# A change to a kernel

A Trainium2 kernel in raw Bass for eight cores. Each change is traced through the code before it is run; then its result is given, and at the end why.

## The inputs

From the reference program:

~~~python
kernel_name = 'mk_seq_preln_d1_jaxref_r8_187753'
_drawn_inputs = setup_inputs
def setup_inputs(seed: int=0):
    np.random.seed(seed)
    _w = jnp.asarray
    def _L0_attn_setup():
        import jax, jax.numpy as jnp
        import numpy as np
        N, L, D_IN, H, HD, D_OUT = (4, 256, 128, 16, 64, 128)
        DIM = H * HD
        key = jax.random.key(seed)
        ks = jax.random.split(key, 5)
        s_in = 1.0 / np.sqrt(D_IN)
        s_d = 1.0 / np.sqrt(DIM)
        return {'data': jax.random.normal(ks[0], (N, L, D_IN), jnp.float32), 'W_qkv': jax.random.uniform(ks[1], (D_IN, 3 * DIM), jnp.float32, -s_in, s_in), 'b_qkv': jax.random.uniform(ks[2], (3 * DIM,), jnp.float32, -s_in, s_in), 'W_out': jax.random.uniform(ks[3], (DIM, D_OUT), jnp.float32, -s_d, s_d), 'b_out': jax.random.uniform(ks[4], (D_OUT,), jnp.float32, -s_d, s_d)}
    _L0_attn_in = _L0_attn_setup()
    def _L0_ffn_setup():
        import jax, jax.numpy as jnp
        import numpy as np
        E = 8
        H = 128
        M = 256
        K = 2
        SE = 1
        BSZ, SEQ = (2, 128)
        W_SCALE = 0.02
        key = jax.random.key(seed)
        ks = jax.random.split(key, 9)
        return {'x': jax.random.normal(ks[0], (BSZ, SEQ, H), jnp.float32), 'gate_w': jax.random.normal(ks[1], (E, H), jnp.float32) * W_SCALE, 'beta': jnp.zeros((E,), jnp.float32), 'gate_proj_w': jax.random.normal(ks[2], (E, H, M), jnp.float32) * W_SCALE, 'up_proj_w': jax.random.normal(ks[3], (E, H, M), jnp.float32) * W_SCALE, 'down_proj_w': jax.random.normal(ks[4], (E, M, H), jnp.float32) * W_SCALE, 'shared_gate_w': jax.random.normal(ks[5], (SE, H, M), jnp.float32) * W_SCALE, 'shared_up_w': jax.random.normal(ks[6], (SE, H, M), jnp.float32) * W_SCALE, 'shared_down_w': jax.random.normal(ks[7], (SE, M, H), jnp.float32) * W_SCALE}
    _L0_ffn_in = _L0_ffn_setup()
    _d = {'L0_attn_data': _L0_attn_in['data'], 'L0_attn_W_qkv': _L0_attn_in['W_qkv'], 'L0_attn_b_qkv': _L0_attn_in['b_qkv'], 'L0_attn_W_out': _L0_attn_in['W_out'], 'L0_attn_b_out': _L0_attn_in['b_out'], 'L0_ffn_gate_w': _L0_ffn_in['gate_w'], 'L0_ffn_beta': _L0_ffn_in['beta'], 'L0_ffn_gate_proj_w': _L0_ffn_in['gate_proj_w'], 'L0_ffn_up_proj_w': _L0_ffn_in['up_proj_w'], 'L0_ffn_down_proj_w': _L0_ffn_in['down_proj_w'], 'L0_ffn_shared_gate_w': _L0_ffn_in['shared_gate_w'], 'L0_ffn_shared_up_w': _L0_ffn_in['shared_up_w'], 'L0_ffn_shared_down_w': _L0_ffn_in['shared_down_w']}
    _x0 = _d['L0_attn_data']
    _d['L0_attn_data'] = jax.random.normal(jax.random.fold_in(jax.random.key(seed), 1), (8, 512, 128), dtype=_x0.dtype)
    del _x0
    return _d
def setup_inputs(seed=0):
    import zlib
    import numpy as np
    out = dict(_drawn_inputs(seed))
    spreads = {'L0_ffn_beta': (0.0, 0.8)}
    factors = {'L0_attn_W_qkv': 3.154,
     'L0_attn_b_out': 3.063,
     'L0_ffn_gate_w': 8.0,
     'L0_ffn_gate_proj_w': 8.0,
     'L0_ffn_up_proj_w': 8.0,
     'L0_ffn_down_proj_w': 8.0,
     'L0_ffn_shared_gate_w': 6.906,
     'L0_ffn_shared_up_w': 6.82,
     'L0_ffn_shared_down_w': 6.831}
    for name, (base, spread) in spreads.items():
        noise = np.random.default_rng([zlib.crc32(name.encode()), seed]).standard_normal(out[name].shape)
        drawn = base * np.exp(spread * noise) if base else spread * noise
        out[name] = jnp.asarray(drawn.astype(out[name].dtype))
    for name, factor in factors.items():
        out[name] = (out[name] * factor).astype(out[name].dtype)
    return out
~~~

## The kernel

This version passes the check below. Parts that the changes do not touch are left out, as marked.

~~~python
from contextlib import ExitStack
import numpy as np
import concourse.bacc as bacc
import concourse.mybir as mybir
from concourse.bass_utils import run_bass_kernel_spmd
F32, F32R, F16, U32 = mybir.dt.float32, mybir.dt.float32r, mybir.dt.float16, mybir.dt.uint32
ALU, ACT, AX = mybir.AluOpType, mybir.ActivationFunctionType, mybir.AxisListType
NCORES = 8
P = 128
L = 512
D = 128
HD = 64
NPAIR = 8
DIM = 2 * HD * NPAIR
KT = L // P
NE, M = 8, 256
MT = M // P
NEXP = NE + 1
WE = 2 * M + MT * D
EPS = 1e-5
SCALE = float(HD) ** -0.5
SHIFT = 32.0
VD = 2 * HD + 1
RAW_SLOTS = 5
def build_program():
# ... lines 26 to 30 left out
    wqk_in = given("wqk", (D, NPAIR, 2, P))
    wv_in = given("wv", (D, DIM))
    wo_in = given("wo", (P, NPAIR, D))
    bias_in = given("bias", (P, 3 * NPAIR + 1))
    gate_in = given("gate", (P, 2 * NE))
# ... lines 36 to 38 left out
    with ctx:
        def sb(name, shape, dt):
            return ctx.enter_context(nc.sbuf_tensor(name, shape, dt))
        def sem(name):
            return ctx.enter_context(nc.semaphore(name))
        def sems(names):
            return [sem(n) for n in names.split()]
# ... lines 46 to 50 left out
        xn = sb("xn", [P, KT, D], F32)
        xT = sb("xT", [P, 2, L], F32R)
        xT_hi, xT_lo = xT[:, 0], xT[:, 1]
        yT = sb("yT", [P, L], F32)
        raw = sb("raw", [P, 2 * DIM + DIM + NPAIR * D], F32)
        raw_qk = raw[:, 0:2 * DIM].rearrange("p (r s d) -> p r s d", r=NPAIR, s=2)
        raw_v = raw[:, 2 * DIM:3 * DIM]
        raw_wo = raw[:, 3 * DIM:].rearrange("p (r d) -> p r d", r=NPAIR)
        raw_exp = [raw[:, i * WE:(i + 1) * WE] for i in range(RAW_SLOTS)]
        wqk = sb("wqk_s", [P, NPAIR, 2, 2, P], F32R)
        wv = sb("wv_s", [P, 2, DIM], F32R)
        wo = sb("wo_s", [P, NPAIR, 2, D], F32R)
        w_exp = sb("w_exp", [P, NEXP, 2, WE], F32R)
        qk = sb("qk", [P, 2, 2, 4, L], F32R)
        q1, q2, k1, k2 = (qk[:, :, :, j] for j in range(4))
        nat = sb("nat", [P, 2, 4, L], F32R)
        oT = sb("oT", [P, 2, L], F32R)
        v_hl = sb("v_hl", [P, KT, 2 * NPAIR, VD], F16)
        prob = sb("prob", [P, 2, 2, KT, L], F16)
        e32 = sb("e32", [P, 2, 2 * L], F32)
        k_first = e32[:, 1, 0:L]
        o_sb = sb("o_sb", [P, KT, P], F32)
        m_row = sb("m_row", [KT, 2, P], F32R)
        mx = sb("mx", [P, 2, KT], F32)
        rec = sb("rec", [P, KT], F32)
        ident = sb("ident", [P, P], F32)
        bias = sb("bias_s", [P, 3 * NPAIR + 1], F32)
        eps = sb("eps", [P, 1], F32)
        stats = sb("stats", [P, KT, 6], F32)
        mv = sb("mv", [P, KT, 2], F32)
        logvar = sb("logvar", [P, KT], F32)
        rstd = sb("rstd", [P, KT], F32)
        gate = sb("gate_s", [P, 2 * NE], F32)
        gsp = sb("gsp", [P, 2, NE], F32R)
        iota8 = sb("iota8", [P, NE], F32)
        route = sb("route", [P, 6, KT, NE], F32)
# ... lines 87 to 95 stand in the diff
        prob32 = prob[:, :, :, :, :].rearrange("p a b c d -> p (a b c d)").bitcast(F32)
# ... lines 97 to 104 stand in the diff
        o_bank, x_bank = bank("o_bank"), bank("x_bank")
        quarter = [b[:, s * L:(s + 1) * L] for b in s_bank for s in range(2)]
        qk_bank = (qv_bank, k_bank)
        H = L // 2
        HALF = [slice(j * H, (j + 1) * H) for j in range(2)]
        HT = KT // 2
# ... lines 111 to 117 stand in the diff
        s_v, s_vh, s_vl, s_ones, s_k2 = sems("v_done v_hi v_lo v_ones k2_ones")
        s_q, s_k, s_kf, s_ot, s_y, s_mt = sems("q_done k_done k_first ot_done y_done mt_done")
        s_mm, s_sm, s_pv, s_exp = sems("max_mm scores_done pv_done exp_done")
        s_qh, s_kh, s_oh, s_mr = sems("q_hi k_hi o_hi mrow")
        s_ql, s_kl, s_ol, s_mx, s_on, s_rec, s_ya, s_pl, s_pd = sems("q_lo k_lo o_lo maxed o_norm o_rec y_acc p_lo p_lo_vector")
        s_put = [sems(f"put_even{h} put_odd{h}") for h in range(2)]
# ... lines 124 to 130 stand in the diff
        m_g, m_u, m_silu, m_sc, m_h, m_hh, m_hl, m_pl, m_dn = sems("g_done u_done silu scaled h_done h_hi h_lo h_lo_pool down_done")
        m_end = sem("last_down_done")
        s_o, s_out = sems("out_done out_put")
        PUT = 3 * 16
        def split3(pe, out_ap, sta_hi, sta_lo, mov_hi, mov_lo, start=True, stop=True):
            pe.matmul(out_ap, sta_hi, mov_hi, start=start, stop=False)
            pe.matmul(out_ap, sta_hi, mov_lo, start=False, stop=False)
            return pe.matmul(out_ap, sta_lo, mov_hi, start=False, stop=stop)
        x2_bank = (qv_bank, x_bank)
        xT_bank = (o_bank, quarter[1], quarter[1], o_bank)
        def ln_tiles(g):
            for i in range(HT):
                t = (g % 2) * HT + i
                yield t, (xn[:, t, :] if g < 2 else x2_bank[g % 2][:, i * D:(i + 1) * D])
        def ln_stats(dve, g):
            for t, src in ln_tiles(g):
                dve.bn_stats(stats[:, t, :], src).then_inc(s_stat, 1)
        def ln_aggr(dve, g):
# ... lines 149 to 151 left out
        def ln_rstd(act, g):
            ts = slice((g % 2) * HT, (g % 2 + 1) * HT)
            act.wait_ge(s_mv, HT * (g + 1))
            act.activation(logvar[:, ts], mv[:, ts, 1], ACT.Ln, bias=eps[:, 0:1]).then_inc(s_lv, 1)
            act.wait_ge(s_lv, g + 1)
            act.activation(rstd[:, ts], logvar[:, ts], ACT.Exp, scale=-0.5).then_inc(s_rstd, 1)
        def ln_norm(dve, g):
            dve.wait_ge(s_rstd, g + 1)
            for t, src in ln_tiles(g):
                dve.tensor_scalar(xn[:, t, :], src, mv[:, t, 0:1], rstd[:, t:t + 1],
                                  ALU.subtract, ALU.mult).then_inc(s_xn, 1)
        def ln_transpose(pe, g):
            for i, (t, _) in enumerate(ln_tiles(g)):
                pe.wait_ge(s_xn, HT * g + i + 1)
                last = pe.transpose(xT_bank[g][:, i * P:(i + 1) * P], xn[:, t, :], ident[:, :])
            last.then_inc(s_tr, 1)
        def xT_high(act, g):
            act.wait_ge(s_tr, g + 1)
            act.activation(xT_hi[:, HALF[g % 2]], xT_bank[g][:, 0:H], ACT.Copy).then_inc(s_xh, 1)
        def xT_low(dve, g):
            dve.wait_ge(s_xh, g + 1)
            dve.tensor_tensor(xT_lo[:, HALF[g % 2]], xT_bank[g][:, 0:H],
                              xT_hi[:, HALF[g % 2]].bitcast(F32), ALU.subtract).then_inc(s_xl, 1)
        FIRST, SECOND = 2, 4
# ... lines 176 to 183 stand in the diff
            act.activation(hi, src, ACT.Copy).then_inc(s_whi, 1)
        def weight_lo(eng, n):
            hi, lo, src = w_parts[n]
            eng.wait_ge(s_whi, n + 1)
            eng.tensor_tensor(lo, src, hi.bitcast(F32), ALU.subtract).then_inc(s_wsp, 1)
        def expert_hi(act, n):
            act.wait_ge(s_er[n % RAW_SLOTS], 16 * (n // RAW_SLOTS + 1))
            act.activation(w_exp[:, n, 0], raw_exp[n % RAW_SLOTS], ACT.Copy).then_inc(s_eh, 1)
        def expert_lo(eng, n, part=slice(0, WE)):
            eng.wait_ge(s_eh, n + 1)
            return eng.tensor_tensor(w_exp[:, n, 1, part], raw_exp[n % RAW_SLOTS][:, part],
# ... lines 195 to 201 stand in the diff
        VCHUNKS, VFIRST, VH, VT = 8, 2, 4, 2
        def v_chunk(i):
            heads, tiles = (i // 2) * VH, (i % 2) * VT
            return slice(heads, heads + VH), slice(tiles, tiles + VT)
        def v_bank(i):
            return o_bank if i == 0 else qv_bank
        def v_bank4(i):
            return v_bank(i)[:, :].rearrange("p (t h d) -> p t h d", t=VT, d=HD)
        def v_at(i, part):
            hs, ts = v_chunk(i)
            return v_hl[:, ts, hs, (slice(0, HD), slice(HD + 1, VD))[part]]
        def max_at(u, h, t):
            if u == 0:
                return (quarter, (o_bank, x_bank, quarter[2], quarter[3]))[h][t]
            if u == 1:
                return ((k_bank, x_bank, o_bank, k_bank), (o_bank, x_bank, qv_bank, x_bank))[h][t]
            if u == 2 and h == 0:
                return (k_bank, x_bank)[t % 2]
            return ((k_bank, qv_bank, x_bank, k_bank), (x_bank, qv_bank, k_bank, k_bank) if u < LAST else (qv_bank, k_bank) * 2)[h][t]
        def mt_at(u, h):
            if u == 0:
                return (quarter[0], x_bank)[h][0:HD + 1, :]
            return (x_bank, x_bank if u == 1 else k_bank)[h][0:KT, 0:P]
        def piece(i):
            return i // 2, i % 2
        LOW_VECTOR = [4 * LAST - 1, 4 * LAST, 4 * LAST + 3]
        def wait_low(eng, n):
            if n in LOW_VECTOR:
                eng.wait_ge(s_pd, LOW_VECTOR.index(n) + 1)
            else:
                eng.wait_ge(s_pl, n + 1 - sum(m < n for m in LOW_VECTOR))
        tail_o_bank = (o_bank, k_bank, o_bank, quarter[2])
        tail_ot_bank = (quarter[0], k_bank)
        def keep_warm(pe, bank, times):
            for _ in range(times):
# ... lines 237 to 243 stand in the diff
            cols = slice(hs.start * HD, hs.stop * HD)
            for j in range(VT):
                t = slice((ts.start + j) * P, (ts.start + j + 1) * P)
                last = split3(pe, v_bank(i)[:, j * VH * HD:(j + 1) * VH * HD], xT_hi[:, t], xT_lo[:, t],
                              wv[:, 0, cols], wv[:, 1, cols])
            last.then_inc(s_v, 1)
        def pe_max(pe, u, h, t):
            ts, hs = slice(t * P, (t + 1) * P), slice(h * HD, (h + 1) * HD)
            pe.wait_ge(s_qh, u + 1)
            pe.wait_ge(s_kh, u + 1)
            pe.matmul(max_at(u, h, t)[:, :], nat[hs, u % 2, 0, ts], nat[hs, u % 2, 2, :],
                      start=True, stop=True).then_inc(s_mm, 1)
        def max_out(u, h, t):
            return mx[:, h, t:t + 1] if u > 0 else o_sb[:, t, HD + h:HD + h + 1]
        def pe_mt(pe, u, h):
            pe.wait_ge(s_mx, 8 * u + 4 * h + 4)
            if u > 0:
                pe.transpose(mt_at(u, h), mx[:, h, :], ident[:, :]).then_inc(s_mt, 1)
                return
            for t in range(KT):
                last = pe.transpose(mt_at(u, h)[:, t * P:(t + 1) * P], o_sb[:, t, h:h + HD + 1], ident[:, :])
            last.then_inc(s_mt, 1)
        def pe_scores(pe, u, i):
# ... lines 267 to 270 left out
            R = HD + 1
            tiles, qs = (range(HT * half, HT * (half + 1)), slice(0, L)) if u < LAST else (range(KT), HALF[half])
            for at, t in enumerate(tiles):
                ts = slice(t * P, (t + 1) * P)
# ... lines 275 to 279 left out
        def pe_pv(pe, u, h, qs, bank=o_bank, first=0):
            for q in qs:
                dst = bank[:, (q - first) * (HD + 1):(q - first + 1) * (HD + 1)]
                for t in range(KT):
                    hi = prob[:, 0, h, t, q * P:(q + 1) * P]
                    lo = prob[:, 1, h, t, q * P:(q + 1) * P]
                    v = v_hl[:, t, 2 * u + h, :]
                    pe.matmul(dst, hi, v[:, 0:HD + 1], start=(t == 0), stop=False)
                    pe.matmul(dst[:, 0:HD], hi, v[:, HD + 1:], start=False, stop=False)
                    last = pe.matmul(dst, lo, v[:, 0:HD + 1], start=False, stop=(t == KT - 1))
            return last
        def pe_pv_first(pe, u, h):
            for i in range(2):
                wait_low(pe, 4 * u + 2 * h + i)
            if (u, h) != (LAST - 1, 1):
                wait(pe, s_on, 2 * u + h)
        def ot_bank(u):
            return x_bank if u < LAST - 1 else qv_bank
        def pe_ot(pe, u):
            pe.wait_ge(s_on, 2 * u + 2)
            for t in range(KT):
                last = pe.transpose(ot_bank(u)[:, t * P:(t + 1) * P], o_sb[:, t, :], ident[:, :])
# ... lines 302 to 308 stand in the diff
            pe.wait_ge(s_kl, 2)
            pe.wait_ge(s_mr, 2)
            pe_max(pe, v, 0, 0)
            pe_max(pe, v, 0, 1)
            pe.wait_ge(s_vl, 1)
            pe_max(pe, v, 0, 2)
            pe_scores(pe, u, 2)
            pe.wait_ge(s_mx, g + 1)
            pe_max(pe, v, 0, 3)
            pe.wait_ge(s_mx, g + 3)
            pe_max(pe, v, 1, 0)
            pe_scores(pe, u, 3)
            pe_mt(pe, v, 0)
            pe_qk(pe, u + 2, 1)
            pe.wait_ge(s_mr, 2 * v + 1)
            pe_max(pe, v, 1, 1)
            pe.wait_ge(s_vl, VFIRST)
# ... lines 326 to 335 left out
            pe.wait_ge(s_kl, v + 2)
# ... lines 337 to 349 left out
        def pe_unit(pe, u):
            v, g = u + 1, 8 * (u + 1)
            if u > 1:
                pe_scores(pe, u, 1)
                pe.wait_ge(s_mr, 2 * v)
                if u <= VCHUNKS - VFIRST:
# ... lines 356 to 383 left out
            pe.wait_ge(s_kl, u + 3)
# ... lines 385 to 389 left out
            if VFIRST + u < VCHUNKS:
# ... lines 391 to 424 left out
        def pe_tail_ot(pe, j):
# ... lines 426 to 428 left out
            for i in range(HT):
                last = pe.transpose(tail_ot_bank[j][:, i * P:(i + 1) * P], o_sb[:, j * HT + i, :], ident[:, :])
            last.then_inc(s_ot, 1)
        def pe_tail_x2(pe, j):
            pe.wait_ge(s_oc, j + 1)
            for i in range(HT):
                ts = slice((j * HT + i) * P, (j * HT + i + 1) * P)
                dst = x2_bank[j][:, i * D:(i + 1) * D]
                last = pe.matmul(dst, o_chan[:, ts], raw_wo[:, LAST], start=False, stop=(i == HT - 1))
            last.then_inc(s_x2, 1)
        def pe_tail(pe):
# ... lines 440 to 456 left out
            for t in range(KT):
                pe.matmul(x2_bank[t // HT][:, (t % HT) * D:(t % HT + 1) * D], yT[:, t * P:(t + 1) * P], ident[:, :],
# ... lines 459 to 468 left out
        def act_hi(act, u, s):
# ... lines 470 to 473 left out
            act.activation(nat[:, u % 2, 2 * s], qk_bank[s][:, :], ACT.Identity,
                           bias=bias[:, s * NPAIR + u:s * NPAIR + u + 1]).then_inc((s_qh, s_kh)[s], 1)
        def act_vh(act, i):
            act.wait_ge(s_v, i + 1)
# ... lines 478 to 494 left out
        def p_low(eng, u, i):
            eng.wait_ge(s_exp, 4 * u + i + 1)
            lows = s_pd if 4 * u + i in LOW_VECTOR else s_pl
            eng.tensor_tensor(prob_at(u, i, 1), by_tile(u, e32[:, i % 2, :]), prob_at(u, i, 0), ALU.subtract).then_inc(lows, 1)
        def act_oh(act, u):
            act.wait_ge(s_ot, u + 1)
            wait(act, s_y, u)
            act.activation(oT[:, 0], ot_bank(u)[:, :], ACT.Identity,
                           bias=bias[:, 2 * NPAIR + u:2 * NPAIR + u + 1]).then_inc(s_oh, 1)
        def act_oc(act, j):
            act.wait_ge(s_ot, LAST + j + 1)
            act.wait_ge(s_el, RAW_SLOTS)
            act.activation(o_chan[:, HALF[j]], tail_ot_bank[j][:, 0:H], ACT.Identity,
                           bias=bias[:, 2 * NPAIR + LAST:2 * NPAIR + LAST + 1]).then_inc(s_oc, 1)
        def dve_ol(dve, u):
            dve.wait_ge(s_oh, u + 1)
            dve.scalar_tensor_tensor(out=oT[:, 1], in0=ot_bank(u)[:, :], scalar=bias[:, 2 * NPAIR + u:2 * NPAIR + u + 1],
                                     in1=oT[:, 0].bitcast(F32), op0=ALU.add, op1=ALU.subtract).then_inc(s_ol, 1)
        def dve_lo(dve, u, s):
            dve.wait_ge((s_qh, s_kh)[s], u + 1)
            dve.scalar_tensor_tensor(out=nat[:, u % 2, 2 * s + 1], in0=qk_bank[s][:, :],
                                     scalar=bias[:, s * NPAIR + u:s * NPAIR + u + 1],
                                     in1=nat[:, u % 2, 2 * s].bitcast(F32), op0=ALU.add,
                                     op1=ALU.subtract).then_inc((s_ql, s_kl)[s], 1)
        def dve_vl(dve, i):
            dve.wait_ge(s_vh, i + 1)
            dve.tensor_tensor(v_at(i, 1), v_bank4(i), v_at(i, 0), ALU.subtract).then_inc(s_vl, 1)
# ... lines 522 to 526 left out
        def dve_mr(dve, u, h):
            dve.wait_ge(s_mt, 2 * u + h + 1)
            wait(dve, s_mp[h], 16 * (u - 1))
            row, src = (m_row[:, h, :], mt_at(u, h)) if u > 0 else (q2[HD:HD + 1, 0, h], mt_at(u, h)[HD:HD + 1, :])
            dve.tensor_scalar(row, src, -1.0, SHIFT, ALU.mult, ALU.add).then_inc(s_mr, 1)
        def dve_norm(dve, u, h, src, ts, n):
            dve.wait_ge(s_pv, n + 1)
            wait(dve, s_on, n)
            o3 = src.rearrange("p (q d) -> p q d", d=HD + 1)
            tiles = ts.stop - ts.start
            dve.reciprocal(rec[:, ts].unsqueeze(2), o3[:, :, HD:HD + 1]).then_inc(s_rec, 1)
            dve.wait_ge(s_rec, n + 1)
            wait(dve, s_ot, u)
            dve.tensor_tensor(o_sb[:, ts, h * HD:(h + 1) * HD], o3[:, :, 0:HD],
                              rec[:, ts].unsqueeze(2).to_broadcast([P, tiles, HD]), ALU.mult).then_inc(s_on, 1)
        def dve_norm_head(dve, u, h, bank=o_bank):
            dve_norm(dve, u, h, bank[:, 0:KT * (HD + 1)], slice(0, KT), 2 * u + h)
        def dve_ya(dve, u):
            dve.wait_ge(s_y, u + 1)
            if u == 0:
                dve.wait_ge(s_xt, 16)
                dve.scalar_tensor_tensor(out=yT[:, :], in0=x_bank[:, :], scalar=bias[:, 3 * NPAIR:], in1=yT[:, :],
                                         op0=ALU.add, op1=ALU.add).then_inc(s_ya, 1)
                return
            dve.wait_ge(s_ya, u)
            dve.tensor_tensor(yT[:, :], x_bank[:, :], yT[:, :], ALU.add).then_inc(s_ya, 1)
        def dve_unit_first(dve):
# ... lines 554 to 561 left out
            dve_lo(dve, u + 2, 1)
            dve_mr(dve, v, 1)
            dve_lo(dve, u + 2, 0)
            dve_norm_head(dve, u, 0)
        def dve_unit(dve, u):
# ... lines 567 to 575 left out
            if nxt2:
                for s in range(2):
                    dve_lo(dve, u + 2, s)
# ... lines 579 to 589 left out
            if VFIRST + u < VCHUNKS:
                dve_vl(dve, VFIRST + u)
        def dve_tail_norm(dve, h, j):
            dve_norm(dve, LAST, h, tail_o_bank[2 * h + j][:, 0:HT * (HD + 1)], slice(j * HT, (j + 1) * HT), 2 * LAST + 2 * h + j)
        def dve_tail(dve):
            p_low(dve, LAST, 0)
            dve_norm_head(dve, LAST - 1, 1, k_bank)
            dve_ya(dve, LAST - 2)
            dve_tail_norm(dve, 0, 0)
            dve_ol(dve, LAST - 1)
            dve_tail_norm(dve, 0, 1)
            p_low(dve, LAST, 3)
            dve_tail_norm(dve, 1, 0)
            dve_ya(dve, LAST - 1)
            dve_tail_norm(dve, 1, 1)
            for j in range(2):
                dve.wait_ge(s_x2, j + 1)
                ln_stats(dve, 2 + j)
                ln_aggr(dve, 2 + j)
            for j in range(2):
# ... lines 610 to 624 stand in the diff
            sp.wait_ge(s_mr, 2 * u + h + 1)
            sp.dma_start(q2[HD:HD + 1, u % 2, h, :].bitcast(F32), m_row[:, h, :].bitcast(F32)).then_inc(s_mp[h], 16)
# ... lines 627 to 633 stand in the diff
                ts = slice(t * P, (t + 1) * P)
                last = split3(pe, k_bank[:, t * NE:(t + 1) * NE], xT_hi[:, ts], xT_lo[:, ts], gsp[:, 0, :], gsp[:, 1, :])
            return last
        def bcast(pe, n):
            pe.wait_ge(s_sel, 2)
            pe.wait_ge(s_cx, 1)
            wait(pe, m_cr, n - 1)
            pe.matmul(c_bank[:, :], sel[:, n - 1], cT, start=True, stop=True).then_inc(m_cb, 1)
        def wait_split(pe, n):
            if n in LATE:
                pe.wait_ge(s_ev, 2 * (LATE.index(n) + 1))
            else:
                pe.wait_ge(s_el, n + 1)
        def up_gate(pe, n, k, cols=slice(0, L)):
            g = slice(k * P, (k + 1) * P)
            wait(pe, m_silu, MT * (n - 1) + k + 1)
            return split3(pe, g_bank[k][:, cols], w_exp[:, n, 0, g], w_exp[:, n, 1, g], xT_hi[:, cols], xT_lo[:, cols])
        def up_value(pe, n, k, cols=slice(0, L)):
            u = slice(M + k * P, M + (k + 1) * P)
            wait(pe, m_h, MT * (n - 1) + k + 1)
            return split3(pe, u_bank[k][:, cols], w_exp[:, n, 0, u], w_exp[:, n, 1, u], xT_hi[:, cols], xT_lo[:, cols])
        def up(pe, n):
            wait_split(pe, n)
            if n == NEXP - 1:
                for k in range(MT):
                    up_gate(pe, n, k).then_inc(m_g, 1)
                for k in range(MT):
                    up_value(pe, n, k).then_inc(m_u, 1)
                return
            for k in range(MT):
# ... lines 664 to 673 stand in the diff
                up_value(pe, n, k).then_inc(m_u, 1)
        def down_half(pe, n, k, bank, cols, start, stop):
            hs, d = h_sp[:, n % 2], slice(2 * M + k * D, 2 * M + (k + 1) * D)
            wait_h_low(pe, n, k)
            pe.matmul(bank[:, cols], w_exp[:, n, 0, d], hs[:, 0, k, cols], start=start, stop=False)
            pe.matmul(bank[:, cols], w_exp[:, n, 0, d], hs[:, 1, k, cols], start=False, stop=False)
            return pe.matmul(bank[:, cols], w_exp[:, n, 1, d], hs[:, 0, k, cols], start=False, stop=stop)
        def down(pe, n):
            if n < NEXP - 1:
                for k in range(MT):
                    last = down_half(pe, n, k, y_bank, slice(0, L), False, n == NEXP - 2 and k == MT - 1)
                last.then_inc(m_dn, 1)
            else:
                pe.wait_ge(m_cr, NEXP - 1)
                for k in range(MT - 1):
                    for j in range(2):
                        down_half(pe, n, k, end_bank[j], HALF[j], k == 0, False)
                for j in range(2):
# ... lines 692 to 695 left out
            act.activation(h_sp[:, n % 2, 0, k], hf[:, n % 2, k], ACT.Copy).then_inc(m_hh, 1)
        LOW_POOL = (NEXP - 2, MT - 1)
        def h_low(eng, n, k):
            eng.wait_ge(m_hh, MT * n + k + 1)
            hs = h_sp[:, n % 2]
            lows = m_pl if (n, k) == LOW_POOL else m_hl
            eng.tensor_tensor(hs[:, 1, k], hf[:, n % 2, k], hs[:, 0, k].bitcast(F32), ALU.subtract).then_inc(lows, 1)
        def wait_h_low(eng, n, k):
            if (n, k) == LOW_POOL:
                eng.wait_ge(m_pl, 1)
            else:
                wait(eng, m_hl, MT * n + k + 1 - ((n, k) > LOW_POOL))
        EARLY = LAST - 1
        LATE = range(EARLY, NEXP)
        with nc.Block() as block:
            @block.sync
            def _(sp):
                for j in range(2):
# ... lines 714 to 729 stand in the diff
                        put_m(sp, u + 1, 1)
                    if u + 2 < NPAIR:
                        put(sp, u + 2, 0)
                        put(sp, u + 2, 1)
                    if u > 0:
                        put_m(sp, u + 1, 1)
                    if u < 2:
                        for n in ((0,), range(1, RAW_SLOTS))[u]:
                            load_expert(sp, n)
                    elif u - 2 + RAW_SLOTS < NEXP:
                        load_expert(sp, u - 2 + RAW_SLOTS)
                for j in range(2):
                    sp.wait_ge(s_o, j + 1)
                    sp.dma_start(out_t[:, HALF[j]], o_out[:, HALF[j]]).then_inc(s_out, 16)
                sp.wait_ge(s_out, 32)
            @block.gpsimd
            def _(pool):
                pool.memset(ident[:, :], 0.0).then_inc(s_cst, 1)
                pool.wait_ge(s_cst, 1)
                pool.affine_select(out=ident[:, :], in_=ident[:, :], compare_op=ALU.not_equal, fill=1.0,
                                   base=0, pattern=[[-1, P]], channel_multiplier=1).then_inc(s_cst, 1)
                pool.memset(o_sb[:, :, 0:HD + 2], 0.0).then_inc(s_oz, 1)
                pool.memset(v_hl[:, :, :, HD:HD + 1], 1.0).then_inc(s_ones, 1)
# ... lines 753 to 786 stand in the diff
                pool.wait_ge(s_osp, 1)
                pool.tensor_tensor(oT[:, 1], o_chan, oT[:, 0].bitcast(F32), ALU.subtract).then_inc(s_osp, 1)
                for n in range(1, NEXP - 1):
                    pool.wait_ge(m_cr, n)
                    for k in range(MT):
                        pool.wait_ge(m_silu, MT * n + k + 1)
                        wait(pool, m_h, MT * (n - 1) + k + 1)
                        pool.tensor_tensor(sc[:, k], sl[:, k], cb[:, n % 2], ALU.mult).then_inc(m_sc, 1)
                h_low(pool, *LOW_POOL)
            @block.vector
            def _(dve):
                dve.memset(eps[:, :], EPS).then_inc(s_eps, 1)
                dve.memset(k2[HD:HD + 1].bitcast(F32), 1.0).then_inc(s_k2, 1)
                dve.wait_ge(s_x[0], 16)
                ln_stats(dve, 0)
                ln_aggr(dve, 0)
                dve.wait_ge(s_x[1], 16)
                ln_stats(dve, 1)
                ln_aggr(dve, 1)
                ln_norm(dve, 0)
                ln_norm(dve, 1)
                xT_low(dve, 0)
                xT_low(dve, 1)
                dve.wait_ge(s_bias, 16)
                dve_lo(dve, 0, 0)
                dve.wait_ge(s_oz, 1)
                for t in range(KT):
                    dve_max(dve, 0, 0, t)
                dve_max(dve, 0, 1, 0)
                dve_mr(dve, 0, 0)
# ... lines 817 to 824 stand in the diff
                    dve_unit(dve, u)
                dve_tail(dve)
                steps = [0]
                def step(ins):
                    ins.then_inc(s_rt, 1)
                    steps[0] += 1
                    return steps[0]
                def by_expert(t):
                    return t.unsqueeze(1).to_broadcast([P, KT, NE])
                dve.wait_ge(s_gs, 3)
                dve.wait_ge(s_sg, 1)
                n = step(dve.tensor_tensor(zb, lg_bank, by_expert(gate[:, NE:]), ALU.add))
                dve.wait_ge(s_rt, n)
                for t in range(KT):
                    n = step(dve.max(top[:, t, :], zb[:, t, :]))
                dve.wait_ge(s_rt, n)
                for t in range(KT):
                    n = step(dve.max_index(idx[:, t, :], top[:, t, :], zb[:, t, :]))
                plus = step(dve.tensor_scalar(sig, sig, 1.0, None, ALU.add))
                dve.wait_ge(s_rt, n)
                n = step(dve.tensor_copy(tmp, idx[:, :, :]))
                dve.wait_ge(s_rt, plus)
                inverse = step(dve.reciprocal(cw, sig))
                dve.wait_ge(s_rt, n)
                n = step(dve.tensor_tensor(both[:, :, :, :], iota8[:, :].unsqueeze(1).unsqueeze(1).to_broadcast([P, KT, 2, NE]),
                                           tmp[:, :, 0:2].unsqueeze(3).to_broadcast([P, KT, 2, NE]), ALU.is_equal))
                dve.wait_ge(s_rt, n)
                n = step(dve.tensor_tensor(mask, both[:, :, 0, :], both[:, :, 1, :], ALU.add))
# ... lines 853 to 859 stand in the diff
                router_steps.append(n)
                for n in range(NEXP):
                    for k in range(MT):
                        dve.wait_ge(m_u, MT * n + k + 1)
                        weighted = 0 < n < NEXP - 1
                        dve.wait_ge(m_sc, MT * (n - 1) + k + 1) if weighted else dve.wait_ge(m_silu, MT * n + k + 1)
                        wait_h_low(dve, n - 2, k)
                        dve.tensor_tensor(hf[:, n % 2, k], u_bank[k], (sc if weighted else sl)[:, k], ALU.mult).then_inc(m_h, 1)
                    if n == 0:
                        dve.wait_ge(s_ct, 1)
                        dve.tensor_copy(cT, ct_bank).then_inc(s_cx, 1)
                    h_low(dve, n, 0)
                    if 1 <= n <= 2 * len(LATE):
                        part = slice((n - 1) % 2 * (WE // 2), ((n - 1) % 2 + 1) * (WE // 2))
                        expert_lo(dve, LATE[(n - 1) // 2], part).then_inc(s_ev, 1)
                    if (n, 1) != LOW_POOL:
                        h_low(dve, n, 1)
                dve.wait_ge(m_dn, NEXP - 1)
                dve.tensor_tensor(yT[:, :], y_bank[:, :], yT[:, :], ALU.add).then_inc(s_ya, 1)
# ... lines 879 to 881 left out
                    dve.wait_ge(m_end, j + 1)
                    dve.tensor_tensor(o_out[:, HALF[j]], end_bank[j][:, HALF[j]], cb[:, (NEXP - 1) % 2, HALF[j]], ALU.mult).then_inc(s_wt, 1)
                for j in range(2):
                    dve.wait_ge(s_wt, j + 1)
                    dve.tensor_tensor(o_out[:, HALF[j]], o_out[:, HALF[j]], yT[:, HALF[j]], ALU.add).then_inc(s_o, 1)
            @block.scalar
            def _(act):
                act.preload_act_table_set("natural_log_exp_and_others")
                act.wait_ge(s_eps, 1)
                for g in range(2):
                    ln_rstd(act, g)
                weight_hi(act, 0)
                for g in range(2):
                    xT_high(act, g)
                weight_hi(act, 1)
                act.wait_ge(s_bias, 16)
                for s in range(2):
# ... lines 899 to 915 stand in the diff
                    if u > 1:
                        act_exp(act, u, 0)
                    act_exp(act, u, 1)
                    if u + 2 < NPAIR:
                        for s in range(2):
                            act_hi(act, u + 2, s)
                    if u + 1 == LAST:
                        expert_hi(act, u - 1)
                    act_exp(act, u, 2)
                    if u < LAST - 1:
                        act_oh(act, u - 1)
                    act_exp(act, u, 3)
                    if u == LAST - 1:
                        act_oh(act, u - 1)
                    if u < VCHUNKS - VFIRST:
                        act_vh(act, VFIRST + u)
                    if u + 1 < LAST:
# ... lines 933 to 944 left out
                act.wait_ge(s_lg, 1)
                act.activation(sig, lg_bank, ACT.Exp, scale=-1.0).then_inc(s_sg, 1)
# ... lines 947 to 974 left out
            def _(pe):
# ... lines 976 to 998 left out
                pe.wait_ge(s_wsp, 2)
# ... lines 1000 to 1010 left out
                pe.wait_ge(s_gs, 3)
                for j in range(2):
                    pe.wait_ge(s_xl, 3 + j)
                    last = logits(pe, j)
                last.then_inc(s_lg, 1)
                up(pe, 0)
                pe.wait_ge(s_osp, 2)
                split3(pe, y_bank[:, :], wo[:, LAST, 0], wo[:, LAST, 1], oT[:, 0], oT[:, 1], stop=False)
# ... lines 1019 to 1027 left out
def kernel(L0_attn_data, L0_attn_W_qkv, L0_attn_b_qkv, L0_attn_W_out, L0_attn_b_out, L0_ffn_gate_w,
# ... lines 1029 to 1034 left out
    wqk = w_qkv[:, :2 * DIM].reshape(D, 2, NPAIR, P).transpose(0, 2, 1, 3)
    bias = np.concatenate([b_qkv.reshape(3 * NPAIR, P).T, np.asarray(L0_attn_b_out).reshape(D, 1)], axis=1)
    gate = np.concatenate([np.asarray(L0_ffn_gate_w).T, np.broadcast_to(np.asarray(L0_ffn_beta), (P, NE))], axis=1)
# ... lines 1038 to 1041 left out
    shared = {
        "wqk": np.ascontiguousarray(wqk),
        "wv": np.ascontiguousarray(w_qkv[:, 2 * DIM:]),
        "wo": np.ascontiguousarray(partition_first(np.asarray(L0_attn_W_out))),
        "bias": np.ascontiguousarray(bias),
        "gate": np.ascontiguousarray(gate),
# ... lines 1048 to 1055 left out
~~~

## The check

Each version is built for the chip and then run in the instruction-level simulator with its race detector on. The run must end, and the outputs must be finite and agree with the reference within bounds. A version can fail by a data race, a semaphore race, a deadlock, NaN or inf, wrong values, a read of memory that it has not written, or a refusal by the build. The simulator fills memory that was never written with NaN and refuses most reads of bytes that still belong to an earlier tile. The race detector takes semaphore waits and drains, with what follows from them, as order. Queue order serves between TensorE's matmuls and transposes, except in the row-tile case below; on another engine it does not order a compute instruction's write after an earlier compute instruction's read, whatever the distance. It also counts as data races, when nothing orders them, two engines on one PSUM bank and 32-partition quadrant, reads included; two matmuls from different row tiles of one tiling mode into one bank and quadrant; and two Pool instructions in which different Q7 cores both read or both write the same 16 partitions, the cores being counted from each operand's start partition. A wait on an engine's compute instruction covers its earlier compute instructions. Most reads of SBUF or PSUM bytes last written under another tensor's name are refused, padding included.

## Change 1, to the kernel above

~~~diff
--- before.py
+++ after.py
@@ -87,9 +87,8 @@
         zb, top, mask, tmp, sig, cw = (route[:, j] for j in range(6))
         idx = sb("idx", [P, KT, NE], U32)
         both = sb("both", [P, KT, 2, NE], F32)
-        c_pad = wv[:, 0, 0:KT * P].rearrange("p (t r) -> p t r", t=KT)
-        c_hl = c_pad[:, :, 0:2 * NE].rearrange("p t (s e) -> p t s e", s=2)
-        sel16 = sb("sel16", [P, NE], F32)
+        c_hl = sb("c_hl", [P, KT, 2, NE], F32R)
+        sel16 = sb("sel16", [2 * NE, NE], F32)
         h_sp = qk[:, 0].rearrange("p h s q -> p (h s q)").rearrange("p (b s m q) -> p b s m q", b=2, s=2, m=MT)
         sl = e32[:, 0].rearrange("p (m q) -> p m q", m=MT)
         sc = e32[:, 1].rearrange("p (m q) -> p m q", m=MT)
@@ -97,8 +96,8 @@
         hf = prob32[:, 0:4 * L].rearrange("p (b m q) -> p b m q", b=2, m=MT)
         cb = prob32[:, 4 * L:6 * L].rearrange("p (b q) -> p b q", b=2)
         o_out = prob32[:, 6 * L:7 * L]
-        cT = nat[:, 0, 0]
-        sel = nat[:, 0, 1:3].rearrange("r j (e m) -> r (j e) m", m=P)
+        cT = nat[0:2 * NE, 0, 0]
+        sel = nat[0:2 * NE, 0, 1:3].rearrange("r j (e m) -> r (j e) m", m=P)
         o_chan = raw[:, (RAW_SLOTS - 1) * WE:(RAW_SLOTS - 1) * WE + L]
         qv_bank, k_bank = bank("q_bank"), bank("k_bank")
         s_bank = [bank(f"scores{i}", 2 * L) for i in range(2)]
@@ -111,7 +110,7 @@
         LAST = NPAIR - 1
         s_x = sems("x_in0 x_in1")
         s_xt, s_bias, s_gate = sems("xt_in bias_in gate_in")
-        s_wr = sems("raw_qk_first_in raw_v_in raw_qk_second_in raw_qk_rest_in raw_wo_in")
+        s_wr = sems("raw_qk_first_in raw_v_in raw_qk_second_in raw_wo_in raw_qk_rest_in")
         s_cst, s_oz, s_sel, s_eps, s_stat, s_mv, s_lv, s_rstd, s_xn = sems("identity o_zeros selectors eps stats mean_var log_var rstd normalised")
         s_tr, s_xh, s_xl, s_x2 = sems("x_transposed x_hi x_lo residual_by_tokens")
         s_whi, s_wsp = sems("w_hi w_split")
@@ -124,7 +123,7 @@
         s_mp = sems("m_put0 m_put1")
         s_er = sems(" ".join(f"raw_expert{i}" for i in range(RAW_SLOTS)))
         s_eh, s_el, s_ev = sems("expert_hi expert_lo expert_lo_vector")
-        s_gs, s_lg, s_rt, s_sg, s_cz = sems("gate_split logits route_step route_exp c_zeros")
+        s_gs, s_lg, s_rt, s_sg = sems("gate_split logits route_step route_exp")
         s_ct, s_cx = sems("c_transposed c_by_expert")
         s_oc, s_osp, s_wt = sems("o_by_channels o_split last_weighted")
         m_cb, m_cr = sems("c_bcast c_read")
@@ -176,8 +175,9 @@
         w_parts = [(wqk[:, 0:FIRST, :, 0, :], wqk[:, 0:FIRST, :, 1, :], raw_qk[:, 0:FIRST]),
                    (wv[:, 0, :], wv[:, 1, :], raw_v),
                    (wqk[:, FIRST:SECOND, :, 0, :], wqk[:, FIRST:SECOND, :, 1, :], raw_qk[:, FIRST:SECOND]),
-                   (wqk[:, SECOND:, :, 0, :], wqk[:, SECOND:, :, 1, :], raw_qk[:, SECOND:]),
-                   (wo[:, :, 0, :], wo[:, :, 1, :], raw_wo)]
+                   (wo[:, :, 0, :], wo[:, :, 1, :], raw_wo),
+                   (wqk[:, SECOND:, :, 0, :], wqk[:, SECOND:, :, 1, :], raw_qk[:, SECOND:])]
+        SPLIT_WO, SPLIT_REST = 4, 5
         def weight_hi(act, n):
             hi, _, src = w_parts[n]
             act.wait_ge(s_wr[n], 16)
@@ -195,7 +195,7 @@
                                      w_exp[:, n, 0, part].bitcast(F32), ALU.subtract)
         def load_expert(sp, n):
             if n < RAW_SLOTS:
-                sp.wait_ge(s_wsp, len(w_parts))
+                sp.wait_ge(s_wsp, SPLIT_REST)
             else:
                 sp.wait_ge(s_el, n - RAW_SLOTS + 1)
             sp.dma_start(raw_exp[n % RAW_SLOTS], exp_in[n]).then_inc(s_er[n % RAW_SLOTS], 16)
@@ -237,7 +237,7 @@
                 pe.transpose(bank[:, 0:P], ident[:, :], ident[:, :])
         def pe_qk(pe, u, s):
             w = wqk[:, u, s]
-            pe.wait_ge(s_wsp, 1 if u < FIRST else 3 if u < SECOND else 4)
+            pe.wait_ge(s_wsp, 1 if u < FIRST else 3 if u < SECOND else SPLIT_REST)
             split3(pe, qk_bank[s][:, :], w[:, 0], w[:, 1], xT_hi, xT_lo).then_inc((s_q, s_k)[s], 1)
         def pe_v(pe, i):
             hs, ts = v_chunk(i)
@@ -302,7 +302,7 @@
             last.then_inc(s_ot, 1)
         def pe_y(pe, u):
             pe.wait_ge(s_ol, u + 1)
-            pe.wait_ge(s_wsp, len(w_parts))
+            pe.wait_ge(s_wsp, SPLIT_WO)
             split3(pe, x_bank[:, :], wo[:, u, 0], wo[:, u, 1], oT[:, 0], oT[:, 1]).then_inc(s_y, 1)
         def pe_unit_first(pe):
             u, v, g = 0, 1, 8
@@ -610,15 +610,22 @@
                 ln_norm(dve, 2 + j)
             for j in range(2):
                 xT_low(dve, 2 + j)
+        HEAD_ROWS = (slice(0, HD), slice(HD, P))
         def put(sp, u, h):
+            put_first(sp, u, h)
+            put_last(sp, u, h)
+        def put_first(sp, u, h):
             sp.wait_ge(s_ql, u + 1)
             sp.wait_ge(s_kh, u + 1)
             if u >= 2:
                 sp.wait_ge(s_sm, 4 * (u - 2) + 2 * h + 2)
-            A, B = slice(0, HD), slice(HD, P)
-            src, par = (A, B)[h], u % 2
+            A = slice(0, HD)
+            src, par = HEAD_ROWS[h], u % 2
             sp.dma_start(qk[A, par, h, 0:3].bitcast(F32), nat[src, par, 0:3].bitcast(F32)).then_inc(s_put[h][par], 16)
             sp.dma_start(k2[A, par, h].bitcast(F32), nat[src, par, 2].bitcast(F32)).then_inc(s_put[h][par], 16)
+        def put_last(sp, u, h):
+            B = slice(HD, P)
+            src, par = HEAD_ROWS[h], u % 2
             sp.wait_ge(s_kl, u + 1)
             sp.dma_start(qk[B, par, h, 0:4:2].bitcast(F32), nat[src, par, 0:4:3].bitcast(F32)).then_inc(s_put[h][par], 16)
         def put_m(sp, u, h):
@@ -627,7 +634,7 @@
         g_bank, u_bank = quarter[0:2], quarter[2:4]
         c_bank, y_bank = qv_bank, x_bank
         lg_bank = k_bank[:, 0:KT * NE].rearrange("p (t e) -> p t e", e=NE)
-        ct_bank = o_bank[:, :]
+        ct_bank = o_bank[0:2 * NE, :]
         end_bank = (o_bank, c_bank)
         def logits(pe, j):
             for t in range(j * HT, (j + 1) * HT):
@@ -664,10 +671,9 @@
                 up_gate(pe, n, k).then_inc(m_g, 1)
                 if k == 0 and n == 1:
                     pe.wait_ge(s_rt, router_steps[0])
-                    pe.wait_ge(s_cz, 1)
                     for t in range(KT):
                         last = pe.transpose(ct_bank[:, t * P:(t + 1) * P],
-                                            c_pad[:, t].bitcast(F32), ident[:, :])
+                                            c_hl[:, t].rearrange("p s e -> p (s e)").bitcast(F32), ident[:, :])
                     last.then_inc(s_ct, 1)
                 if k == 1 and n == 1:
                     bcast(pe, 1)
@@ -714,16 +720,19 @@
                     ts = slice(j * HT, (j + 1) * HT)
                     sp.dma_start(xn[:, ts, :], x_in[:, ts, :]).then_inc(s_x[j], 16)
                 sp.dma_start(raw_qk[:, 0:FIRST], wqk_in[:, 0:FIRST]).then_inc(s_wr[0], 16)
+                sp.dma_start(bias[:, :], bias_in).then_inc(s_bias, 16)
                 sp.dma_start(raw_v, wv_in).then_inc(s_wr[1], 16)
-                sp.dma_start(bias[:, :], bias_in).then_inc(s_bias, 16)
                 sp.dma_start(raw_qk[:, FIRST:SECOND], wqk_in[:, FIRST:SECOND]).then_inc(s_wr[2], 16)
-                sp.dma_start(raw_qk[:, SECOND:], wqk_in[:, SECOND:]).then_inc(s_wr[3], 16)
+                for h in range(2):
+                    put_first(sp, 0, h)
+                for h in range(2):
+                    put_last(sp, 0, h)
+                sp.dma_start(raw_wo, wo_in).then_inc(s_wr[3], 16)
+                put(sp, 1, 0)
+                put(sp, 1, 1)
+                sp.dma_start(raw_qk[:, SECOND:], wqk_in[:, SECOND:]).then_inc(s_wr[4], 16)
                 sp.dma_start(yT[:, :], xt_in).then_inc(s_xt, 16)
-                sp.dma_start(raw_wo, wo_in).then_inc(s_wr[4], 16)
                 sp.dma_start(gate[:, :], gate_in).then_inc(s_gate, 16)
-                for u in range(2):
-                    put(sp, u, 0)
-                    put(sp, u, 1)
                 for u in range(NPAIR - 1):
                     put_m(sp, u + 1, 0)
                     if u == 0:
@@ -753,34 +762,36 @@
                 pool.iota(iota8[:, :], pattern=[[1, NE]], base=0, channel_multiplier=0,
                           allow_small_or_imprecise_dtypes=True).then_inc(s_gs, 1)
                 pool.wait_ge(s_cst, 2)
-                pool.tensor_tensor(sel16[:, :], ident[:, 0:NE], ident[:, NE:2 * NE], ALU.add).then_inc(s_sel, 1)
-                for n in range(2):
-                    weight_lo(pool, n)
+                pool.tensor_tensor(sel16[:, :], ident[0:2 * NE, 0:NE], ident[0:2 * NE, NE:2 * NE], ALU.add).then_inc(s_sel, 1)
+                weight_lo(pool, 0)
                 pool.wait_ge(s_kf, 1)
                 pool.tensor_tensor(nat[:, 0, 3], k_first, nat[:, 0, 2].bitcast(F32), ALU.subtract).then_inc(s_kl, 1)
-                for n in range(2, len(w_parts)):
-                    weight_lo(pool, n)
-                pool.wait_ge(s_gate, 16)
-                pool.tensor_copy(gsp[:, 0, :], gate[:, 0:NE]).then_inc(s_gs, 1)
-                pool.wait_ge(s_gs, 2)
-                pool.tensor_tensor(gsp[:, 1, :], gate[:, 0:NE], gsp[:, 0, :].bitcast(F32), ALU.subtract).then_inc(s_gs, 1)
+                weight_lo(pool, 1)
+                weight_lo(pool, 2)
                 for u in range(LAST):
                     for i in range(4):
                         if 4 * u + i not in LOW_VECTOR:
                             p_low(pool, u, i)
+                        if (u, i) == (0, 1):
+                            weight_lo(pool, 3)
+                    if u == 0:
+                        weight_lo(pool, 4)
+                    if u == 1:
+                        pool.wait_ge(s_gate, 16)
+                        pool.tensor_copy(gsp[:, 0, :], gate[:, 0:NE]).then_inc(s_gs, 1)
+                        pool.wait_ge(s_gs, 2)
+                        pool.tensor_tensor(gsp[:, 1, :], gate[:, 0:NE], gsp[:, 0, :].bitcast(F32), ALU.subtract).then_inc(s_gs, 1)
                     if u == LAST - 1:
                         expert_lo(pool, u - 2).then_inc(s_el, 1)
                     if u not in (0, LAST - 2):
                         expert_lo(pool, u - 1).then_inc(s_el, 1)
                 for i in (1, 2):
                     p_low(pool, LAST, i)
-                pool.wait_ge(s_v, VCHUNKS)
-                pool.memset(c_pad.bitcast(F32), 0.0).then_inc(s_cz, 1)
                 pool.wait_ge(s_mm, 8 * LAST)
                 for h in range(2):
                     pool.wait_ge(s_put[h][0], PUT * (NPAIR // 2))
                 pool.wait_ge(s_sel, 1)
-                pool.tensor_copy(sel, sel16[:, :].unsqueeze(2).to_broadcast([P, NE, P])).then_inc(s_sel, 1)
+                pool.tensor_copy(sel, sel16[:, :].unsqueeze(2).to_broadcast([2 * NE, NE, P])).then_inc(s_sel, 1)
                 pool.wait_ge(s_oc, 2)
                 pool.wait_ge(s_y, LAST)
                 pool.tensor_copy(oT[:, 0], o_chan).then_inc(s_osp, 1)
@@ -817,8 +828,8 @@
                 for t in range(1, KT):
                     dve_max(dve, 0, 1, t)
                 dve_lo(dve, 1, 0)
+                dve_lo(dve, 1, 1)
                 dve_mr(dve, 0, 1)
-                dve_lo(dve, 1, 1)
                 dve_vl(dve, 0)
                 dve_unit_first(dve)
                 for u in range(1, LAST):
@@ -853,7 +864,6 @@
                 dve.wait_ge(s_rt, n)
                 n = step(dve.tensor_tensor(cw, cw, mask, ALU.mult))
                 dve.wait_ge(s_rt, n)
-                dve.wait_ge(s_cz, 1)
                 n = step(dve.tensor_copy(c_hl[:, :, 0, :], cw))
                 dve.wait_ge(s_rt, n)
                 n = step(dve.tensor_tensor(c_hl[:, :, 1, :], cw, c_hl[:, :, 0, :].bitcast(F32), ALU.subtract))
@@ -899,17 +909,17 @@
                     act_hi(act, 0, s)
                 act.activation(k_first, k_bank[:, :], ACT.Identity, bias=bias[:, NPAIR:NPAIR + 1]).then_inc(s_kf, 1)
                 weight_hi(act, 2)
-                weight_hi(act, 3)
                 for s in range(2):
                     act_hi(act, 1, s)
-                weight_hi(act, 4)
                 act_exp(act, 0, 0)
                 for i in range(VFIRST):
                     act_vh(act, i)
+                weight_hi(act, 3)
                 for i in range(1, 4):
                     act_exp(act, 0, i)
                 for s in (1, 0):
                     act_hi(act, 2, s)
+                weight_hi(act, 4)
                 act_exp(act, 1, 0)
                 act_vh(act, VFIRST)
                 for u in range(1, LAST):
~~~

### Trace

1. Hunks in order, no judgement:
 - Own tensor `c_hl` [128,4,2,8]; `sel16` [16,8]; `c_pad` gone from `wv`.
 - `cT` and `sel` cut to rows 0:16 of `nat`.
 - `s_wr` names and `w_parts` swap: part 3 is `wo`, part 4 is the rest of `wqk`. `s_cz` gone. `SPLIT_WO` = 4, `SPLIT_REST` = 5.
 - `load_expert`, `pe_qk` and `pe_y` wait on those constants.
 - `put` is split into `put_first` and `put_last`.
 - `ct_bank` becomes `o_bank[0:16]`; PE transposes read `c_hl` and drop the `s_cz` wait.
 - SP issues the bias earlier, both units' puts before the `wqk` rest load, and `raw_wo` between them.
 - Pool: `s_kl` before `weight_lo(1)`; `weight_lo(3)` and `(4)` and the gate split move into the unit loop; the memset and its `s_v` wait go.
 - DVE: `dve_lo(1,1)` moves before `dve_mr(0,1)`; a `s_cz` wait goes.
 - ACT: `weight_hi(3)` after the two `act_vh`, `weight_hi(4)` after `act_hi(2,·)`.

2. Space. The large tensors sum: xn 2048, xT 4096, yT 2048, raw 16384, wqk 16384, wv 8192, wo 8192, w_exp 55296, qk 32768, nat 16384, oT 4096, v_hl 16512, prob 16384, e32 8192, o_sb 2048, m_row 1024: 210048 bytes. The small ones (mx 32, rec 16, ident 512, bias 100, eps 4, stats 96, mv 32, logvar 16, rstd 16, gate 64, gsp 64, iota8 32, route 768, idx 128, both 256, c_hl 256, sel16 32) give 2424. Total 212472; rounding each to 32 bytes adds 104, giving 212576. The Trainium skill's SBUF page leaves about 208 KiB. It fits by about 250 bytes, if lines 46-50 allocate nothing in SBUF.

3. Weight counts. `weight_lo` runs only on Pool, in order 0,1,2,3,4, and `weight_hi` on ACT in order 0..4. After part 3 `s_wsp` is 4 and `wo` is split, which is `pe_y`'s wait. After part 4 it is 5, which is `pe_qk` for u >= 4. Units 2 and 3 need 3. `s_wr[3]` now belongs to `raw_wo` and `s_wr[4]` to the rest, as the SP lines have it. `raw_exp[4]` covers columns 3072..3840, over `raw_wo`; the load waits for 5, so both splits are done.

4. Could the late loads close a cycle? SP issues parts 0, 1 and 2, then waits `s_ql`, `s_kh` and `s_kl` >= 1. `s_kl` 1 comes from Pool after `weight_lo(0)` and `s_kf`; ACT raises `s_kf` before any wait on part 2. Then `raw_wo` goes out. `put(1,·)` waits for 2 on the same three: ACT's `act_hi(1,s)` sits behind only `weight_hi(2)`, whose load is already issued. Then the rest goes out.
 ACT: `weight_hi(3)` after `act_exp(0,0)` and two `act_vh`. Those need V, hence `s_wsp` 2, which Pool gives right after `s_kl`. Nothing in that chain waits for `raw_wo`.

5. Pool in unit 0: `p_low(0,0)`, `p_low(0,1)`, `weight_lo(3)` (needs `s_whi` 4, raised before `act_exp(0,1)`), `p_low(0,2)`, `p_low(0,3)`, `weight_lo(4)`. The last needs `weight_hi(4)`, behind `act_hi(2,1)` and `act_hi(2,0)`. These need `pe_qk(2,·)`, hence `s_wsp` 3, already there. `act_exp(1,0)` follows `weight_hi(4)`, and of Pool it waits directly only for a `p_low` of unit 0. SP's `load_expert(0)` waits for 5 after `put(2,·)`; none of the producers above needs a later SP line. No cycle in print.
 A middle unit, u = 2, issues `pe_qk(4,·)` on 5, long met. The gate split at u = 1 keeps `s_gs` at 1 (iota), 2, 3, and the gate DMA is issued without further waits.

6. Split puts. Unit 0 issues two DMAs on `s_put[0][0]`, two on `s_put[1][0]`, then one each: still 3 × 16 per head and parity, so `PUT` holds. `put_first` reads nat 0..2 (q hi, q lo, k hi), guarded by `s_ql` and `s_kh`. `put_last` reads nat 0 and 3 and waits `s_kl`. Destinations are disjoint: rows A against B, and the B rows of index 3, where DVE writes ones, are not touched.

7. DVE swap. `dve_mr(0,1)` is still `s_mr` 2. Does any reader take it through `s_kl` 2? `pe_unit_first` waits `s_kl` 2 and then `s_mr` 2 before `pe_max(pe, v, 0, 1)` writes `x_bank`, the bank `mt_at(0,1)` used. So that reuse is covered directly.
 Could `dve_lo(1,1)` starve? It needs `s_kh` 2 from `pe_qk(1,1)`, which writes `k_bank`; neither unit-0 max tiles nor `mt_at(0,1)` use that bank. PE's prologue (976-998) is left out, so its order cannot be read.

8. `s_kl` has two producers: Pool's first increment and DVE's second. Could DVE's meet `put_last(0)`'s wait for 1? DVE waits `s_kh` 2, hence ACT, hence `pe_qk(1,1)`. Whether PE waits on `s_kl` 1 before refilling `k_bank` is in the left-out lines. The old order had `dve_mr(0,1)`'s `s_mt` 2 wait in front as well, so this remains an open point, not a shown fault.

9. Router data. Both halves of `c_hl` are written by DVE (`[:, :, 0, :]`, then `[:, :, 1, :]`) and the PE waits `router_steps[0]` before reading. Each transpose takes [128,16] to [16,128], filling `o_bank[0:16]` over 4 × 128 columns; `tensor_copy(cT, ct_bank)` is [16,512] on both sides. `sel16` row r has a one at e = r and e = r − 8, and `sel` is 2 × 4 experts × 128. `bcast` contracts K = 16, giving hi + lo over 128 rows. Every row it reads was written, so the zero padding has no remaining reader.
 Row tiles: all `bcast` matmuls start at row 0, in one row tile; the full-height matmuls in that bank are another tiling mode.

10. Waits that left. Pool's `s_v` guarded only the overlay on `wv`. DVE's `s_cz` also covered Pool's `p_low(LAST,1)` and `(LAST,2)`, which read the prob bytes that become `hf`. The first `hf` write waits `m_u` 1 from PE, and PE passed `wait_low` on those p_lows before P·V, so the order stands. PE's lost wait was for the zero padding, which is gone; `sel` is covered by `pe.wait_ge(s_sel, 2)` in `bcast`, as before. Pool writes `sel` after `s_mm` 56 and both put totals, as before.

11. Operands: all new Pool slices start at partition 0, so core k meets the same partitions as its neighbours. None touches PSUM.

12. Weighing. No printed line gives a certain fault. The riskiest new access is DVE writing `hf` without `s_cz`, closed by `dve.wait_ge(m_u, MT * n + k + 1)`. The residual risks are the unseen PE prologue around `pe_qk(1,1)` (a semaphore race on `s_kl`) and the thin SBUF margin. The forecast is that it passes.

Verdict before the run: it passes the check (chance of passing: 77 in 100).

### Result

The version failed with a semaphore race.

~~~text
SemaphoreRace: DVE (I-431) increments semaphore 145:k_lo from 1 to 2 and is not ordered after SP (I-67)'s wait for it >= 1, which can be met by Pool (I-236) (incremented it to 1) and also by this update: on hardware the wait may pass after either.
~~~

## Trying a fix

Step 8 found this: k_lo is `s_kl`; Pool I-236 raises it to 1, DVE I-431, `dve_lo(dve, 1, 1)`, to 2, and SP I-67 is a `put_last(sp, 0, h)` wait. The moved call needs an order behind Pool's increment; one DVE wait supplies it and keeps the move.

~~~diff
--- before.py
+++ after.py
@@ -829,4 +829,5 @@
                     dve_max(dve, 0, 1, t)
                 dve_lo(dve, 1, 0)
+                dve.wait_ge(s_kl, 1)
                 dve_lo(dve, 1, 1)
                 dve_mr(dve, 0, 1)
~~~

DVE's increment to 2 now follows the increment to 1 that SP's wait counts, which is enough even if SP waits later. Pool's increment needs only `weight_lo(pool, 0)` and `s_kf`, both independent of this DVE point, so no cycle appears. Later `s_kl` increments all come from DVE. No space or count changes. A second race or deadlock behind the first, likely in the left-out PE prologue, is the remaining risk. Chance of passing: 85 in 100.

The patched version passed the check.

The run confirms that one DVE wait clears the report, and no second race or deadlock showed; the patched version was not run on a chip. It cures the fault: Pool's write must end before DVE's increment, so a count of 1 can again only mean that Pool has written `nat[:, 0, 3]`. The move stays. The forecast's "needs only" is too narrow: `pool.wait_ge(s_cst, 2)` stands in front as well, fed by Pool itself.

## Why change 1 failed

For a wait for at least a count, an increment that the wait did not count is safe if it is ordered after the wait, or after the increments that the wait counted. The moved call had neither: its own wait is only on `s_kh` >= 2, and ACT and PE can reach that without Pool's subtraction as far as the printed lines show.

Before the change, `dve_mr(dve, 0, 1)` stood in front with its wait `s_mt` >= 2. That wait likely carried the order through PE; the PE lines are not printed.

A chip could be harmed: if DVE came first, SP could copy K low bytes of unit 0 that Pool had not yet written to `nat[:, 0, 3]` (not run).

The trace in hindsight. Step 8 found the exact pair, then left it as "an open point, not a shown fault". It rested the answer on whether PE waits on `s_kl` before refilling `k_bank`. The printed code gives a reason to expect no such wait: Pool subtracts from `k_first`, a copy in `e32` that ACT makes and signals by `s_kf`, so the bank may be refilled before Pool's subtraction is done.

Step 8 also noticed that the `s_mt` 2 wait had dropped out from in front, which was the order most likely lost. Step 12 named the race on `s_kl` only as a residual risk, put the `hf` write first as the riskiest access, and forecast a pass, which was wrong.

Step 6 was too quick: "`put_last` reads nat 0 and 3 and waits `s_kl`" took the count as proof of Pool's write without asking who could raise it. Step 7 tested the swap only for readers of `s_mr` and for starvation. The space sums of step 2 and the weight counts of step 3 hold.

To carry over. When a call that raises a semaphore is moved ahead of another wait on its engine, and a different engine gives that semaphore's earlier count, check that the later increment is still ordered after the earlier one or after every wait for the lower count.
